# A change to a kernel

A Trainium2 kernel in raw Bass. Each change is traced through the code before it is run; then its result is given, and at the end why.

## The inputs

From the reference program:

~~~python
kernel_name = 'mk_macaron_d1_jaxref_r4_257eb4'
_drawn_inputs = setup_inputs
def setup_inputs(seed: int=0):
    np.random.seed(seed)
    _w = jnp.asarray
    def _L0_attn_setup():
        import jax, jax.numpy as jnp
        import numpy as np
        MASK_VAL = -1000000000.0
        D_MODEL = 256
        N_HEADS = 16
        key = jax.random.key(seed)
        ks = jax.random.split(key, 7)
        b, n, d = (2, 512, D_MODEL)
        def xavier(k, shape):
            fan_in, fan_out = (shape[1], shape[0])
            lim = float(np.sqrt(6.0 / (fan_in + fan_out)))
            return jax.random.uniform(k, shape, jnp.float32, -lim, lim)
        return {'x': jax.random.normal(ks[0], (b, n, d), jnp.float32), 'Wq': xavier(ks[1], (d, d)), 'bq': jnp.zeros((d,), jnp.float32), 'Wkv': xavier(ks[2], (2 * d, d)), 'bkv': jnp.zeros((2 * d,), jnp.float32), 'Wo': xavier(ks[3], (d, d)), 'bo': jnp.zeros((d,), jnp.float32)}
    _L0_attn_in = _L0_attn_setup()
    def _L0_ffn_setup():
        import jax, jax.numpy as jnp
        import numpy as np
        CAPACITY_FACTOR = 1.25
        key = jax.random.key(seed)
        ks = jax.random.split(key, 6)
        B, S, H, E = (4, 1024, 256, 8)
        scale = 1.0 / np.sqrt(H)
        return {'tokens': jax.random.normal(ks[0], (B, S, H), dtype=jnp.float32), 'gate_w': jax.random.normal(ks[1], (E, H), dtype=jnp.float32) * scale, 'w1': jax.random.normal(ks[2], (E, H, H), dtype=jnp.float32) * scale, 'b1': jax.random.normal(ks[3], (E, H), dtype=jnp.float32) * 0.01, 'w2': jax.random.normal(ks[4], (E, H, H), dtype=jnp.float32) * scale, 'b2': jax.random.normal(ks[5], (E, H), dtype=jnp.float32) * 0.01}
    _L0_ffn_in = _L0_ffn_setup()
    _d = {'L0_attn_x': _L0_attn_in['x'], 'L0_attn_Wq': _L0_attn_in['Wq'], 'L0_attn_bq': _L0_attn_in['bq'], 'L0_attn_Wkv': _L0_attn_in['Wkv'], 'L0_attn_bkv': _L0_attn_in['bkv'], 'L0_attn_Wo': _L0_attn_in['Wo'], 'L0_attn_bo': _L0_attn_in['bo'], 'L0_ffn_gate_w': _L0_ffn_in['gate_w'], 'L0_ffn_w1': _L0_ffn_in['w1'], 'L0_ffn_b1': _L0_ffn_in['b1'], 'L0_ffn_w2': _L0_ffn_in['w2'], 'L0_ffn_b2': _L0_ffn_in['b2']}
    _x0 = _d['L0_attn_x']
    _d['L0_attn_x'] = jax.random.normal(jax.random.fold_in(jax.random.key(seed), 1), (8, 1024, 256), dtype=_x0.dtype)
    del _x0
    return _d
def setup_inputs(seed=0):
    import zlib
    import numpy as np
    out = dict(_drawn_inputs(seed))
    spreads = {'L0_attn_bq': (0.0, 0.8), 'L0_attn_bkv': (0.0, 0.1), 'L0_attn_bo': (0.0, 0.1)}
    factors = {}
    for name, (base, spread) in spreads.items():
        noise = np.random.default_rng([zlib.crc32(name.encode()), seed]).standard_normal(out[name].shape)
        drawn = base * np.exp(spread * noise) if base else spread * noise
        out[name] = jnp.asarray(drawn.astype(out[name].dtype))
    for name, factor in factors.items():
        out[name] = (out[name] * factor).astype(out[name].dtype)
    return out
~~~

## The kernel

This version passes the check below. Parts that the changes do not touch are left out, as marked.

~~~python
import concourse.bass as bass
from concourse import mybir
from contextlib import ExitStack
FP32 = mybir.dt.float32
BF16 = mybir.dt.bfloat16
INT32 = mybir.dt.int32
ALU = mybir.AluOpType
ACT = mybir.ActivationFunctionType
AX = mybir.AxisListType
ADD_REDUCE = bass.bass_isa.ReduceOp.add
B, S, D = 8, 1024, 256
H, HD = 16, 16
HG, NG = 4, 4
P = 128
TB = S // P
NT = B * TB
DC = D // P
CW = 512
CT = CW // P
NCH = B * S // CW
TOP2_EARLY = (B - 1) * TB - CT
LOADS = 4
E = 8
CAP = int(1.25 * B * S / E)
EPS = 1e-5
KROWS = 6 * HD
MPARTS = 3
MROWS = MPARTS * HG
VW = HD + 1
BIG = 3.0e38
NU = 48
NGRP = NU // HG
RUNS = ((0, 3, 0), (3, 2, 1), (5, 1, 2))
STACK_DMAS = 2 * len(RUNS)
PLACE = {
    "v": (5, 9, 18, 21), "otr3": (1, 12), "qk3": (15, 24), "x_norm": (8, 24), "xt": (27, 30, 38, 44),
    "bo": (8, 20, 28, 36), "ont": (1, 10, 20, 30), "wo": (7, 16, 25, 36), "otr0": (13, 33), "qk0": (4, 23),
    "otr1": (0, 9), "qk1": (5, 26), "gate0": (4, 19, 23, 31, 43),
    "otr2": (1, 9), "qk2": (5, 22), "gate1": (4, 18, 26, 31, 37),
    "end": (24, 26, 29, 32, 35), "top2": 17,
    "mtr": (8, 7, 5, 7),
}
PROLOGUE_FIRST, PROLOGUE_STEP = 2, 9
NORM_STEP = 1
NORM_LAG = 9
Q2_LAG, Q3_LAG = 3, 5
MFIN_PARTS = 5
OEV_AT = 0
EARLY = 15
def group_shape(g):
    if g < CT:
        return 0, g, g * P, True
    jb = g - CT
    return 1, jb, max(0, jb - CT) * P, jb >= CT
def max_units():
    full = [(ib, h, 0, CW, False) for ib in range(CT, TB) for h in range(HG)]
    diag = [(ib, h, ib // CT * CW, (ib % CT + 1) * P, True) for ib in range(TB) for h in range(HG)]
    out = []
    for i, f in enumerate(full):
        out += [f, diag[2 * i], diag[2 * i + 1]]
    return out
MAX_UNITS = max_units()
def step_plan(hg, prev, nxt):
    extra = {}
    def put(u, *events):
        extra.setdefault(u, []).extend(events)
    def norm_jobs(kind, c, u):
        for t in range(CT):
            put(u + NORM_STEP * t, ("lnstat", kind, c, t))
            put(u + NORM_LAG + NORM_STEP * t, ("lnnorm", kind, c, t))
        put(u + NORM_STEP * CT - NORM_STEP + 1, ("lnaggr", kind, c))
    def project():
        hq = (hg + NG - 1) % NG
        for c, u in enumerate(PLACE[f"qk{hq}"]):
            put(u, ("use", "qk", hq, c))
            put(u + Q2_LAG, ("q2", hq, c))
            put(u + Q3_LAG, ("q3", hq, c))
    def heads_out():
        hq = (hg + NG - 1) % NG
        for c, u in enumerate(PLACE[f"otr{hq}"]):
            put(u, ("use", "otr", hq, c))
    def gate_jobs(c):
        norm, *units = PLACE[f"gate{c}"]
        norm_jobs("last", c, norm)
        for u, job in zip(units, (("xg", c, 0), ("xg", c, 1), ("lg", c), ("lt", c, "last"))):
            put(u, ("use",) + job)
# ... lines 87 to 107 left out
    if hg >= 2 and prev:
        gate_jobs(hg - 2)
    if hg == NG - 1 and not nxt:
        for u, job in zip(PLACE["end"], (("otr", 3, 0), ("ont", 0), ("wo", 0, "this"), ("ont", 1),
                                                 ("wo", 1, "this"))):
            put(u, ("use",) + job)
        norm_jobs("this", 0, NU - 1 - NORM_LAG - NORM_STEP * (CT - 1))
        put(PLACE["top2"], ("top2",))
    if hg < NG - 1 or nxt:
        for k in range(MFIN_PARTS):
            put(NU - EARLY + k, ("mfin", k))
        put(NU - EARLY + PLACE["mtr"][hg], ("use", "mtr", 0), ("use", "mtr", 1))
    plan = []
    for g in range(NGRP):
        for h in range(HG):
            plan.append(("st", g, h))
            if h == 0 and not (hg == 0 and not prev and g < 2):
                plan.append(("pv", (g - 2) % NGRP))
            if h == OEV_AT and g in (1, CT + 1) and not (hg == 0 and not prev and g == 1):
                plan.append(("oev", int(g == 1)))
            u = HG * g + h + EARLY
# ... lines 129 to 132 left out
    return [(hg,) + e for e in plan]
def batch_plan(prev, nxt):
    return [e for hg in range(NG) for e in step_plan(hg, prev, nxt)]
def prologue_plan():
    def project(hq, c):
        return [(3, "use", "qk", hq, c), (3, "q2", hq, c), (3, "q3", hq, c)]
    plan = project(0, 0) + project(0, 1) + [(3, "use", "v", j) for j in range(4)]
    halves = [(hq, c) for hq in range(1, NG) for c in range(2)]
    for u in range(NU + EARLY):
        if u == NU:
            plan += [(3, "mfin", k) for k in range(MFIN_PARTS)]
        plan.append((3, "s", 1 + u // NU, u % NU))
        for i, half in enumerate(halves):
            first = PROLOGUE_FIRST + i * PROLOGUE_STEP
            plan += [job for job, at in zip(project(*half), (first, first + 7, first + 9)) if at == u]
        if u == NU + 2:
            plan += [(3, "use", "mtr", 0), (3, "use", "mtr", 1)]
    return plan
def epilogue_plan():
    def use(*a):
        return (0, "use") + a
    def norm(c):
        return ([(0, "lnstat", "last", c, t) for t in range(CT)] + [(0, "lnaggr", "last", c)]
                + [(0, "lnnorm", "last", c, t) for t in range(CT)])
    plan = [(0, "pv", NGRP - 2), (0, "pv", NGRP - 1), (0, "oev", 1), use("xg", 0, 0), use("xg", 0, 1),
            use("otr", 3, 1), use("ont", 2), use("lg", 0), use("wo", 2, "last"), use("ont", 3),
            use("lt", 0, "last"), use("wo", 3, "last"), (0, "out")]
    return plan + norm(1) + [use("xg", 1, 0), use("xg", 1, 1), use("lg", 1), use("lt", 1, "last")]
BATCH = {"last": -1, "this": 0, "next": 1}
def count(plan, kind):
    return sum(e[1] == kind for e in plan)
def make_sections():
    before = {"use": 0, "lnaggr": NCH, "lnnorm": CT * NCH}
    out = []
    for plan, times, b in ((prologue_plan(), 1, -1), (batch_plan(False, True), 1, 0),
                           (batch_plan(True, True), B - 2, 1), (batch_plan(True, False), 1, B - 1),
                           (epilogue_plan(), 1, B)):
        out.append((plan, times, b, dict(before)))
        for k in before:
            before[k] += times * count(plan, k)
    return out, before
SECTIONS, COUNTS_AFTER = make_sections()
def walk(eng, handle):
    for plan, times, b0, start in SECTIONS:
        def events(b):
            seen = dict.fromkeys(start, 0)
            for hg, kind, *a in plan:
                def n(k, more=0):
                    if times == 1:
                        return start[k] + seen[k] + more
                    per = count(plan, k)
                    return b * per + (start[k] + seen[k] + more - per * b0)
                handle(b, n, hg, kind, *a)
                if kind in seen:
                    seen[kind] += 1
        if times == 1:
            events(b0)
        else:
            with eng.Fori(b0, b0 + times) as b:
                events(b)
def wait(eng, sem, value):
    if not isinstance(value, int) or value > 0:
        eng.wait_ge(sem, value)
def program(nc, x, wqk_t, wv_t, wo_t, bqk, bv, bo, gate_t, w1_t, b1, w2_t, b2, out):
    with ExitStack() as ctx:
        ctx.enter_context(nc.allow_non_contiguous_dma(reason="biases and gate columns"))
        def sb(name, shape, dt=FP32):
            return ctx.enter_context(nc.sbuf_tensor(name, shape, dt))
        def pb(name):
            return ctx.enter_context(nc.psum_tensor(name, [P, CW], FP32))
        def sem(name):
            return ctx.enter_context(nc.semaphore(name))
# ... lines 205 to 226 left out
        q_stack = sb("q_stack", [P, NG, HG, S], BF16)
        k_stack = sb("k_stack", [P, NG, HG, S], BF16)
        v_aug = sb("v_aug", [P, TB, H, VW])
        probs = sb("probs", [P, 2, HG, CW])
        o_raw = sb("o_raw", [P, S])
        sum_inv = sb("sum_inv", [P, CT * HG, 1])
        o_tok = sb("o_tok", [P, TB, D])
        o_t = sb("o_t", [P, DC, 2 * P])
        max_diag = sb("max_diag", [P, 2, HG, TB])
        max_full = sb("max_full", [P, 2, HG, CT])
        max_rest = sb("max_rest", [P, HG, TB])
        max_parts = sb("max_parts", [P, MPARTS, HG, TB], BF16)
        row_of_head = sb("row_of_head", [32, HG, 1], BF16)
        lg_t = sb("lg_t", [P, P])
        logits = sb("logits", [P, NT, E])
        rank = sb("rank", [P, 1, E])
        counts = sb("counts", [P, E])
        total = sb("total", [P, E])
        kept = sb("kept", [P, 1, E])
        any_kept = sb("any_kept", [P, 1])
        flag = sb("flag", [P, 1], INT32)
        def gate_tables(wide, narrow):
            return ([w[:, 0:NT * E].rearrange("p (t e) -> p t e", e=E) for w in wide]
                    + [narrow[:, i * NT:(i + 1) * NT].rearrange("p (t e) -> p t e", e=1) for i in range(2)])
# ... lines 251 to 266 left out
        misc = pb("misc")
        misc16 = misc[:, :].bitcast(BF16)
        gate_bank = ((*st_bank, s_bank[0]), (s_bank[1], s_bank[2], o_bank, misc))
        part_dram = nc.dram_tensor("part_dram", [NG, 2, 3, HG * HD, S], BF16, kind="Internal").ap()
# ... lines 271 to 277 left out
        misc_free = sem("misc_free")
# ... lines 279 to 285 left out
        stack_in = [sem(f"stack_in{i}") for i in range(NG)]
        st_full = sem("st_full")
        exp_done = sem("exp_done")
        sel_done = sem("sel_done")
        pv_done = sem("pv_done")
        o_out = sem("o_out")
        s_full = sem("s_full")
        max_done = sem("max_done")
        mparts_ready = sem("mparts_ready")
        max_rows_set = sem("max_rows_set")
        max_rows_ready = sem("max_rows_ready")
        bo_added = sem("bo_added")
        out_written = sem("out_written")
        counted = sem("counted")
        totalled = sem("totalled")
        flag_ready = sem("flag_ready")
        baton = [sem(f"baton{i}") for i in range(2)]
        moe_weights_in = [sem(f"moe_weights_in{i}") for i in range(2)]
        wait_passed = {name: sem(f"wait_passed_{name}") for name in ("sync", "gpsimd", "vector")}
        WEIGHT_DMAS = 6
        CONSTS = 2
        STACK_IN = 16 * STACK_DMAS
        GATE_TURNS, CHUNK_TURNS, EXPERT_TURNS = 3, 5, 5
        TURNS = CHUNK_TURNS + E * EXPERT_TURNS
        def lin(b, k, c):
            return b * k + c
        def passed(eng, name):
            eng.sem_inc(wait_passed[name], 1)
        def x_tiles(t0, n):
            return x_all[:, bass.ds(t0, n), :]
        def row_out(t, width):
            return misc[:, t * width:(t + 1) * width]
        def vector_stats(t, tile):
            nc.vector.bn_stats(stats[:, t, :], x_tiles(tile, 1)[:, 0, :])
        def vector_aggregate(eng):
            eng.drain()
            for t in range(CT):
                last = nc.vector.bn_aggr(mean_var[:, t, :], stats[:, t, :])
            return last
        def vector_normalise(t, tile, dst=xn):
            return nc.vector.tensor_scalar(dst[:, t, :], x_tiles(tile, 1)[:, 0, :], mean_var[:, t, 0:1],
                                           rstd[:, t:t + 1], ALU.subtract, ALU.mult)
        def pool_rstd(eng, fenced, value):
            nc.gpsimd.tensor_scalar_add(rstd[:, :], mean_var[:, :, 1], EPS).then_inc(fenced, 1)
            eng.wait_ge(fenced, value)
            return nc.gpsimd.tensor_tensor(rstd[:, :], rstd[:, :], neg_half[:, :], ALU.pow)
        rstd_sum = sem("rstd_sum")
# ... lines 333 to 338 left out
        def gate_xt_of(chunk, odd):
            if isinstance(chunk, int) and chunk < S // CW:
                return x_t[:, :, chunk * CW:(chunk + 1) * CW]
            return gate_xt[odd]
        def gate_pipeline(eng, stages, body):
            def peeled(i):
                body(i % LOADS, {k: i - k for k in range(stages) if 0 <= i - k < NCH})
            for i in range(LOADS):
                peeled(i)
            with eng.Fori(1, NCH // LOADS) as four:
                for slot in range(LOADS):
                    body(slot, {k: four * LOADS + (slot - k) for k in range(stages)})
            for i in range(NCH, NCH + stages - 1):
                peeled(i)
        moe_rstd_sum = [sem(f"moe_rstd_sum{i}") for i in range(2)]
        def tensor_gate_logits(bank, xt):
            for dc in range(DC):
                for t in range(CT):
                    last = nc.tensor.matmul(bank[32 * t:32 * t + 32, 0:P], w_gate[:, dc, :],
                                            xt[:, dc, t * P:(t + 1) * P], start=dc == 0, stop=dc == DC - 1)
            return last
        def tensor_transpose_tiles(dst, src, t0):
            for dc in range(DC):
                for t in range(2):
                    i = 2 * dc + t
                    last = nc.tensor.transpose(dst[:, i * P:(i + 1) * P],
                                               src[:, t0 + t, dc * P:(dc + 1) * P], ident[:, :])
            return last
        def pair_view(bank):
            return bank[:, :].rearrange("p (c t) -> p c t", c=DC)
        def logits_view(bank):
            return bank[:, 0:P].rearrange("p (t e) -> p t e", t=CT)[:, :, 0:E]
        def moe_value(c, e, turn):
            if e is None:
                return c * TURNS + (GATE_TURNS + turn)
            return c * TURNS + (e * EXPERT_TURNS + (GATE_TURNS + CHUNK_TURNS + turn))
# ... lines 375 to 396 left out
        def _(eng):
# ... lines 398 to 407 left out
            def moe_sync(layer):
                def expert(c, e):
                    eng.wait_ge(baton[layer], moe_value(c, e, 0))
                    passed(eng, "sync")
                    for dst, src in ((w1_e, w1_t[bass.ds(e, 1), :, :].rearrange("e (c p) f -> p (e c) f", p=P)),
                                     (w2_e, w2_t[bass.ds(e, 1), :, :].rearrange("e (c p) f -> p (e c) f", p=P)),
                                     (b1_e, b1[bass.ds(e, 1), :].rearrange("e (c p) -> p (e c)", p=P)),
                                     (b2_e, b2[bass.ds(e, 1), :].partition_broadcast(P))):
                        eng.dma_start(dst, src).then_inc(moe_weights_in[layer], 16)
                moe_experts(eng, layer, None, None, expert)
            def handle(b, n, hg, kind, *a):
                if kind == "q3":
                    hq, c = a
                    m = (4, hq if hg == 0 else hq + NG)
                    eng.wait_ge(part3_ready, lin(b, 2 * m[0], 2 * m[1] + c + 1))
                    passed(eng, "sync")
                    if c == 0:
                        wait(eng, stack_in[hq], lin(b, STACK_IN, 0 if hg == 0 else STACK_IN))
                    for qk in range(2):
                        eng.dma_start(part_dram[hq, qk, :, :, c * CW:(c + 1) * CW].rearrange("k p c -> p k c"),
                                      parts[qk * HG * HD:(qk + 1) * HG * HD, c, :, :]).then_inc(parts_out[c], 16)
                    if c == 1:
                        for half in range(2):
                            eng.wait_ge(parts_out[half], lin(b, 32 * m[0], 32 * m[1] + 32))
                            passed(eng, "sync")
                        wait(eng, pv_done, lin(b, NGRP * m[0], NGRP * (m[1] - 3)))
                        for r, times, part in RUNS:
                            rows = slice(r * HD, (r + times) * HD)
                            eng.dma_start(q_stack[rows, hq, :, :].rearrange("r h c -> r (h c)"),
                                          part_dram[hq, 0, 0:times, :, :].rearrange("k (d h) c -> (k d) (h c)", h=HG))\
                               .then_inc(stack_in[hq], 16)
                            eng.dma_start(k_stack[rows, hq, :, :].rearrange("r h c -> r (h c)"),
                                          part_dram[hq, 1, part, :, :].rearrange("(d h) c -> d (h c)", h=HG)
                                          .partition_broadcast(times)).then_inc(stack_in[hq], 16)
                elif kind == "out":
                    eng.wait_ge(misc_free, n("use", 1))
                    passed(eng, "sync")
                    eng.dma_start(out[bass.ds(b * TB - TB, TB), :, :].rearrange("t p d -> p t d"),
                                  x_tiles(b * TB - TB, TB)).then_inc(out_written, 16)
            moe_sync(0)
            walk(eng, handle)
            eng.wait_ge(out_written, 16 * B)
            moe_sync(1)
            with eng.If(eng.value_load(flag[0:1, 0:1], min_val=0, max_val=1) > 0):
# ... lines 452 to 456 left out
        def _(eng):
# ... lines 458 to 461 left out
            nc.gpsimd.memset(row_of_head[:, :, :], 0.0)
            nc.gpsimd.memset(qk_scale[:, :], 1.0).then_inc(consts_step, 1)
            eng.wait_ge(consts_step, 1)
            nc.gpsimd.affine_select(out=ident[:, :], in_=ident[:, :], compare_op=ALU.not_equal, fill=1.0,
                                    base=0, pattern=[[-1, P]], channel_multiplier=1)
            nc.gpsimd.affine_select(out=causal[:, CW - P:CW], in_=causal[:, CW - P:CW], compare_op=ALU.is_ge,
                                    fill=-BIG, base=0, pattern=[[-1, P]], channel_multiplier=1)
            nc.gpsimd.memset(qk_scale[0:HG * HD, :], HD ** -0.5)
            for e in range(E):
                nc.gpsimd.memset(rank[:, 0, e:e + 1], float(E - e))
            nc.gpsimd.memset(v_aug[:, :, :, HD:VW], 1.0).then_inc(consts_step, 1)
            eng.wait_ge(consts_step, 2)
            for k in range(MPARTS):
                nc.gpsimd.affine_select(out=row_of_head[:, :, :], in_=row_of_head[:, :, :],
                                        compare_op=ALU.not_equal, fill=1.0, base=-HG * k,
                                        pattern=[[-1, HG], [0, 1]], channel_multiplier=1).then_inc(max_rows_ready, 1)
                eng.wait_ge(max_rows_ready, k + 1)
            nc.gpsimd.tensor_copy(ident16[:, :], ident[:, :]).then_inc(consts_ready, 1)
            with eng.Fori(0, NCH) as c:
                eng.wait_ge(stats_ready, c + 1)
                passed(eng, "gpsimd")
                pool_rstd(eng, rstd_sum, c + 1).then_inc(rstd_ready, 1)
            def moe_pool(layer):
                eng.wait_ge(counted, layer + 1)
                nc.gpsimd.partition_all_reduce(total[:, :], counts[:, :], P, ADD_REDUCE).then_inc(totalled, 1)
                def chunk(c, i, turn):
                    eng.wait_ge(baton[layer], turn(1))
                    passed(eng, "gpsimd")
                    pool_rstd(eng, moe_rstd_sum[layer], i + 1).then_inc(baton[layer], 1)
                moe_experts(eng, layer, None, chunk, lambda c, e: eng.nop())
            def handle(b, n, hg, kind, *a):
                if kind == "st":
                    g, h = a
                    if h == HG - 1 and group_shape(g)[3]:
                        eng.wait_ge(exp_done, lin(b, NU * NG, NU * hg + HG * g + HG))
                        passed(eng, "gpsimd")
                        now = probs[:, g % 2, :, 0:P]
                        nc.gpsimd.affine_select(out=now, in_=now, compare_op=ALU.is_ge, fill=0.0, base=0,
                                                pattern=[[0, HG], [1, P]], channel_multiplier=-1)\
                            .then_inc(sel_done, 1)
                elif kind == "lnaggr":
                    eng.wait_ge(stats_ready, n("lnaggr", 1))
                    passed(eng, "gpsimd")
                    pool_rstd(eng, rstd_sum, n("lnaggr", 1)).then_inc(rstd_ready, 1)
                elif kind == "use" and a[0] == "qk":
                    hq, c = a[1:]
                    m = hq if hg == 0 else hq + NG
                    wait(eng, part3_ready, lin(b, 2 * NG, 2 * m + c))
                    eng.wait_ge(misc_free, n("use", 2))
                    nc.gpsimd.tensor_tensor(rest[:, :], qk32[:, :], parts[:, c, 0, :], ALU.subtract)\
                        .then_inc(rest_ready, 1)
                elif kind == "q3":
                    hq, c = a
                    m = hq if hg == 0 else hq + NG
                    eng.wait_ge(part2_ready, lin(b, 2 * NG, 2 * m + c + 1))
                    nc.gpsimd.tensor_tensor(parts[:, c, 2, :], rest[:, :], parts[:, c, 1, :], ALU.subtract)\
                        .then_inc(part3_ready, 1)
                elif kind == "bo":
                    eng.wait_ge(xn_ready, n("lnnorm"))
                    now = x_tiles(b * TB + 2 * a[0], 2)
                    nc.gpsimd.tensor_tensor(now, now, bo_row[:, :, :].to_broadcast([P, 2, D]), ALU.add)\
                        .then_inc(bo_added, 1)
            eng.wait_ge(rstd_ready, NCH)
            nc.gpsimd.sem_inc(misc_free, 1)
            eng.wait_ge(weights_in, 16 * WEIGHT_DMAS)
            eng.wait_ge(misc_free, 1)
            moe_pool(0)
            walk(eng, handle)
            moe_pool(1)
        @block.scalar
        def _(eng):
# ... lines 533 to 540 left out
            def gate_round(slot, chunk):
                odd = slot % 2
                if 0 in chunk:
                    wait(eng, gate_lg_full, chunk[0] - 1)
                    for j in range(2):
                        eng.wait_ge(gate_xt_full, chunk[0] * 2 + (j + 1))
                        nc.scalar.activation(gate_xt_of(chunk[0], odd)[:, :, 2 * j * P:2 * (j + 1) * P],
                                             pair_view(gate_bank[odd][j]), ACT.Copy).then_inc(gate_xt_taken, 1)
                if 1 in chunk:
                    eng.wait_ge(gate_lg_full, chunk[1] + 1)
                    wait(eng, gate_lt_full, chunk[1] - 1)
                    nc.scalar.activation(gate_lg[1 - odd], gate_bank[1 - odd][2][:, 0:P], ACT.Copy)\
                        .then_inc(gate_lg_taken, 1)
                if 2 in chunk:
                    eng.wait_ge(gate_lt_full, chunk[2] + 1)
                    nc.scalar.activation(logits[:, bass.ds(chunk[2] * CT, CT), :], logits_view(gate_bank[odd][3]),
                                         ACT.Copy).then_inc(gate_lt_taken, 1)
            eng.wait_ge(max_rows_ready, MPARTS)
            for hq in range(NG):
# ... lines 560 to 564 left out
                def gate():
                    eng.wait_ge(baton[layer], 1)
                    _, work, left, _, _ = tables[layer]
                    nc.scalar.activation(work, left, ACT.Exp).then_inc(baton[layer], 1)
                def chunk(c, i, turn):
                    eng.wait_ge(baton[layer], turn(4))
                    for dc in range(DC):
                        dst = xg_t[:, dc, :] if i is c else x_t[:, dc, c * CW:(c + 1) * CW]
                        last = nc.scalar.activation(dst, st_bank[dc][:, :], ACT.Copy)
                    last.then_inc(baton[layer], 1)
                def expert(c, e):
                    eng.wait_ge(baton[layer], moe_value(c, e, 1))
                    for fc in range(DC):
                        nc.scalar.activation(hidden[:, fc, :], st_bank[fc][:, :], ACT.Identity,
                                             bias=b1_e[:, fc:fc + 1])
                    eng.drain()
                    nc.scalar.activation(hidden_e, hidden, ACT.Exp, scale=-1.0).then_inc(baton[layer], 1)
                moe_experts(eng, layer, gate, chunk, expert)
            def evict(b, n, hg, what, *a):
# ... lines 584 to 586 left out
                if what == "v":
                    j = a[0]
                    nc.scalar.activation(v_aug[:, 2 * j:2 * j + 2, :, 0:HD],
                                         misc[:, :].rearrange("p (t h d) -> p t h d", t=2, d=HD), ACT.Copy)\
                        .then_inc(misc_free, 1)
                elif what == "qk":
                    hq, c = a
                    m = hq if hg == 0 else hq + NG
                    wait(eng, parts_out[c], lin(b, 32 * NG, 32 * m))
                    wait(eng, rest_ready, lin(b, 2 * NG, 2 * m + c))
                    for dst in (qk32[:, :], parts[:, c, 0, :]):
                        last = nc.scalar.activation(dst, misc[:, :], ACT.Identity, bias=qk_bias[:, hq:hq + 1],
                                                    scale=qk_scale[:, :])
                    last.then_inc(misc_free, 1)
                elif what == "xt":
                    c, j = a
                    t0 = c * CW + 2 * j * P
                    nc.scalar.activation(x_t[:, :, t0:t0 + 2 * P], pair_view(misc), ACT.Copy).then_inc(misc_free, 1)
                elif what == "xg":
                    j = a[1]
                    nc.scalar.activation(xg_t[:, :, 2 * j * P:2 * (j + 1) * P], pair_view(misc), ACT.Copy)\
                        .then_inc(misc_free, 1)
                elif what == "lg":
                    nc.scalar.activation(lg_t[:, :], misc[:, 0:P], ACT.Copy).then_inc(misc_free, 1)
                elif what == "lt":
                    nc.scalar.activation(logits[:, bass.ds(b * TB + (a[0] * CT + BATCH[a[1]] * TB), CT), :], logits_view(misc),
                                         ACT.Copy).then_inc(misc_free, 1)
                elif what == "ont":
                    for dc in range(DC):
                        last = nc.scalar.activation(o_t[:, dc, :], misc[:, dc * 2 * P:(dc + 1) * 2 * P],
                                                    ACT.Identity, bias=v_bias[:, dc:dc + 1])
                    last.then_inc(misc_free, 1)
                elif what == "mtr":
                    c, hm = a[0], (hg + 1) % NG
                    rows = slice(KROWS, KROWS + MROWS)
                    nc.scalar.activation(q_stack[rows, hm, :, c * CW:(c + 1) * CW],
                                         misc[rows, :].rearrange("p (o c) -> p o c", o=1)
                                         .to_broadcast([MROWS, HG, CW]), ACT.Copy)\
                        .then_inc(misc_free, 1)
                    eng.drain().then_inc(max_rows_set, 1)
            def handle(b, n, hg, kind, *a):
                if kind == "st":
                    g, h = a
                    u = HG * g + h
                    off = group_shape(g)[2]
                    if h == 0:
                        wait(eng, pv_done, lin(b, NGRP * NG, NGRP * hg + g - 1))
                    eng.wait_ge(st_full, lin(b, NU * NG, NU * hg + u + 1))
                    nc.scalar.activation(probs[:, g % 2, h, 0:CW - off], st_bank[u % 3][:, 0:CW - off], ACT.Exp)\
                        .then_inc(exp_done, 1)
                elif kind == "oev":
                    c = a[0]
                    eng.wait_ge(pv_done, lin(b, NGRP * NG, NGRP * hg + (CT, 0)[c]))
                    nc.scalar.activation(o_raw[:, c * CW:(c + 1) * CW], o_bank[:, :], ACT.Copy).then_inc(o_out, 1)
                elif kind == "use":
                    evict(b, n, hg, *a)
# ... lines 643 to 647 left out
        def _(eng):
            for bank in st_bank + s_bank + [o_bank, misc]:
                nc.vector.memset(bank[:, :], 0.0)
            eng.drain().then_inc(consts_ready, 1)
            def gate_round(slot, chunk):
                odd = slot % 2
                if 0 in chunk:
                    c = chunk[0]
                    eng.wait_ge(x_in[slot], (c - slot) * (16 // LOADS) + 16)
                    wait(eng, stats_ready, c)
                    for t in range(CT):
                        vector_stats(t, c * CT + t)
                if 1 in chunk:
                    c = chunk[1]
                    eng.wait_ge(rstd_ready, c + 1)
                    wait(eng, gate_xt_full, c * 2 - 2)
                    for t in range(CT):
                        vector_normalise(t, c * CT + t, gate_xn[1 - odd]).then_inc(xn_ready, 1)
# ... lines 666 to 704 left out
            def moe_vector(layer):
# ... lines 706 to 708 left out
                def gate():
# ... lines 710 to 723 left out
                    eng.drain()
                    vec.tensor_scalar(work, work, 0.5, None, ALU.mult).then_inc(baton[layer], 1)
                def chunk(c, i, turn):
                    eng.wait_ge(baton[layer], turn(0))
                    for t in range(CT):
                        vector_stats(t, c * CT + t)
                    vector_aggregate(eng).then_inc(baton[layer], 1)
                    eng.wait_ge(baton[layer], turn(2))
                    for t in range(CT):
                        last = vector_normalise(t, c * CT + t)
                    last.then_inc(baton[layer], 1)
                weight = work.rearrange("p t e -> p (t e)")
                def expert(c, e):
# ... lines 737 to 740 left out
                    eng.drain()
                    vec.tensor_tensor(hidden, hidden, hidden_e, ALU.mult).then_inc(baton[layer], 1)
                    eng.wait_ge(baton[layer], moe_value(c, e, 4))
                    for j in range(2):
# ... lines 745 to 750 left out
                        last = vec.scalar_tensor_tensor(out=tile, in0=y_e[:, t, :],
                                                        scalar=weight[:, bass.ds(c * (CT * E) + e + t * E, 1)],
                                                        in1=tile, op0=ALU.mult, op1=ALU.add)
                    last.then_inc(baton[layer], 1)
                moe_experts(eng, layer, gate, chunk, expert)
            def handle(b, n, hg, kind, *a):
                if kind == "s":
                    ahead, u = a
                    ib, h, j0, width, diag = MAX_UNITS[u]
                    eng.wait_ge(s_full, lin(b, NU * NG, NU * (hg + ahead) + u + 1))
                    if diag:
                        passed(eng, "vector")
                    bank = s_bank[u % 3][:, 0:width]
                    if diag:
                        nc.vector.tensor_tensor_reduce(out=bank, in0=bank, in1=causal[:, CW - width:CW],
                                                       scale=1.0, scalar=-BIG, op0=ALU.add, op1=ALU.max,
                                                       accum_out=max_diag[:, (hg + ahead) % 2, h, ib:ib + 1]).then_inc(max_done, 1)
                    else:
                        nc.vector.tensor_reduce(max_full[:, (hg + ahead) % 2, h, ib - CT:ib - CT + 1], bank, AX.X, ALU.max)\
                            .then_inc(max_done, 1)
                elif kind == "mfin":
                    step = (hg + 1) % 2
                    mx, rest_of = max_diag[:, step, :, :], max_rest[:, :, :]
                    eng.drain()
                    if a[0] == 0:
                        late = max_diag[:, step, :, CT:TB]
                        nc.vector.tensor_tensor(late, late, max_full[:, step, :, :], ALU.max)
                    elif a[0] == 1:
                        nc.vector.tensor_scalar(max_parts[:, 0, :, :], mx, -1.0, None, ALU.mult)
                    elif a[0] == 2:
                        nc.vector.scalar_tensor_tensor(out=rest_of, in0=mx, scalar=-1.0,
                                                       in1=max_parts[:, 0, :, :], op0=ALU.mult, op1=ALU.subtract)
                    elif a[0] == 3:
                        nc.vector.tensor_copy(max_parts[:, 1, :, :], rest_of)
                    else:
                        nc.vector.tensor_tensor(max_parts[:, 2, :, :], rest_of, max_parts[:, 1, :, :],
                                                ALU.subtract).then_inc(mparts_ready, 1)
                elif kind in ("lnstat", "lnnorm"):
                    what, c, t = a
                    tile = lin(b, TB, BATCH[what] * TB + c * CT + t)
                    if kind == "lnstat":
                        if t == 0:
                            eng.drain()
                        vector_stats(t, tile)
                    else:
                        if t == 0:
# ... lines 797 to 801 left out
                elif kind == "top2":
                    eng.wait_ge(misc_free, n("use", 1))
                    top2(1, 0, TOP2_EARLY)
                elif kind == "q2":
                    hq, c = a
                    m = hq if hg == 0 else hq + NG
                    eng.wait_ge(rest_ready, lin(b, 2 * NG, 2 * m + c + 1))
                    nc.vector.tensor_copy(parts[:, c, 1, :], rest[:, :]).then_inc(part2_ready, 1)
                elif kind == "use" and a[0] == "otr":
                    hq, c = a[1:]
# ... lines 812 to 815 left out
                    nc.vector.tensor_tensor(
# ... lines 817 to 819 left out
                        sum_inv[:, :, :].to_broadcast([P, CT * HG, HD])
                        .rearrange("p (t h) d -> p t h d", t=CT), ALU.mult).then_inc(misc_free, 1)
                elif kind == "use" and a[0] == "wo":
                    j, what = a[1:]
                    eng.wait_ge(misc_full, n("use", 1))
                    eng.wait_ge(bo_added, lin(b, 4, j + 1 + BATCH[what] * 4))
                    now = x_tiles(b * TB + (2 * j + BATCH[what] * TB), 2)
                    nc.vector.tensor_tensor(now, misc[:, :].rearrange("p (t d) -> p t d", t=2), now, ALU.add)\
                        .then_inc(misc_free, 1)
            eng.wait_ge(gate_lt_taken, NCH)
            top2(0, 0, NT)
# ... lines 831 to 838 left out
        def _(eng):
# ... lines 840 to 859 left out
                def chunk(c, i, turn):
                    eng.wait_ge(baton[layer], turn(3))
                    for t in range(CT):
                        for dc in range(DC):
                            last = nc.tensor.transpose(st_bank[dc][:, t * P:(t + 1) * P],
                                                       xn[:, t, dc * P:(dc + 1) * P], ident[:, :])
                    last.then_inc(baton[layer], 1)
# ... lines 867 to 882 left out
            def fill(b, n, hg, what, *a):
                wait(eng, misc_free, n("use", 1))
                if what == "v":
                    for t in range(2):
# ... lines 887 to 902 left out
                elif what == "otr":
                    hq, c = a
                    own = hq == hg
                    eng.wait_ge(o_out, lin(b, 2 * NG, 2 * (hg + own) + c - 1))
                    for t in range(CT):
                        t0 = c * CW + t * P
                        last = nc.tensor.transpose(misc[:, t * P:(t + 1) * P], o_raw[:, t0:t0 + P], ident[:, :])
                elif what == "ont":
                    last = tensor_transpose_tiles(misc, o_tok, 2 * a[0])
                elif what == "wo":
                    for t in range(2):
                        for dc in range(DC):
                            last = nc.tensor.matmul(misc[:, t * D:(t + 1) * D], o_t[:, dc, t * P:(t + 1) * P],
                                                    w_o[:, dc, :], start=dc == 0, stop=dc == DC - 1)
                elif what == "mtr":
                    c = a[0]
                    eng.wait_ge(mparts_ready, lin(b, NG, hg + 2))
                    for t in range(CT):
                        last = nc.tensor.matmul(misc[KROWS:KROWS + MROWS, t * P:(t + 1) * P],
                                                max_parts[:, :, :, :].rearrange("p k h t -> p (k h) t")[:, :, c * CT + t],
                                                ident16[:, :], start=True, stop=True)
                last.then_inc(misc_full, 1)
            def handle(b, n, hg, kind, *a):
                if kind == "st":
                    g, h = a
                    qc, jb, off, _ = group_shape(g)
                    u = HG * g + h
                    if u == 0:
                        eng.wait_ge(stack_in[hg], lin(b, STACK_IN, STACK_IN))
                        eng.wait_ge(max_rows_set, lin(b, 2 * NG, 2 * hg + 2))
                    wait(eng, exp_done, lin(b, NU * NG, NU * hg + u - 2))
                    nc.tensor.matmul(st_bank[u % 3][:, 0:CW - off],
                                     k_stack[0:KROWS + MROWS, hg, h, jb * P:(jb + 1) * P],
                                     q_stack[0:KROWS + MROWS, hg, h, qc * CW + off:(qc + 1) * CW],
                                     start=True, stop=True).then_inc(st_full, 1)
                elif kind == "s":
                    ahead, u = a
                    hm = (hg + ahead) % NG
                    ib, h, j0, width, _ = MAX_UNITS[u]
                    if u == 0:
                        eng.wait_ge(stack_in[hm], lin(b, STACK_IN, STACK_IN * (1 + (hg + ahead) // NG)))
                    wait(eng, max_done, lin(b, NU * NG, NU * (hg + ahead) + u - 2))
                    nc.tensor.matmul(s_bank[u % 3][:, 0:width], q_stack[0:KROWS, hm, h, ib * P:(ib + 1) * P],
                                     k_stack[0:KROWS, hm, h, j0:j0 + width], start=True, stop=True)\
                        .then_inc(s_full, 1)
                elif kind == "pv":
                    g = a[0]
                    back = g >= NGRP - 2
                    of = hg - back
                    _, jb, off, diag = group_shape(g)
                    if g == 0:
                        wait(eng, o_out, lin(b, 2 * NG, 2 * hg))
                    if g == CT:
                        eng.wait_ge(o_out, lin(b, 2 * NG, 2 * hg + 1))
                    if hg == 0 and not back and jb % 2 == 0 and diag:
                        eng.wait_ge(misc_free, n("use", 1))
                    if diag:
                        eng.wait_ge(sel_done, lin(b, 8 * NG, 8 * of + (g if g < CT else g - CT) + 1))
                    else:
                        eng.wait_ge(exp_done, lin(b, NU * NG, NU * of + HG * g + HG))
                    for h in range(HG):
                        last = nc.tensor.matmul(o_bank[32 * h:32 * h + VW, off:CW],
                                                v_aug[:, jb, of % NG * HG + h, :],
                                                probs[:, g % 2, h, 0:CW - off], start=g in (0, CT),
                                                stop=g in (CT - 1, NGRP - 1))
                    last.then_inc(pv_done, 1)
                elif kind == "use":
                    fill(b, n, hg, *a)
# ... lines 971 to 975 left out
_OUT_SHAPE = (NT, P, D)
def kernel(L0_attn_x, L0_attn_Wq, L0_attn_bq, L0_attn_Wkv, L0_attn_bkv, L0_attn_Wo, L0_attn_bo,
# ... lines 978 to 981 left out
    def grouped(q, k):
        parts = [p.reshape(p.shape[:-1] + (NG, HG, HD)).swapaxes(-1, -2).reshape(p.shape[:-1] + (NG, HG * HD))
                 for p in (q, k)]
        return np.concatenate(parts, axis=-1)
# ... lines 986 to 1004 left out
    args = [nc.dram_tensor(n, v.shape, mybir.dt.from_np(v.dtype), kind="ExternalInput").ap()
            for n, v in arrays.items()]
    out = nc.dram_tensor("out", _OUT_SHAPE, FP32, kind="ExternalOutput").ap()
# ... lines 1008 to 1011 left out
~~~

## The check

Each version is built for the chip and then run in the instruction-level simulator with its race detector on. The run must end, and the outputs must be finite and agree with the reference within bounds. A version can fail by a data race, a semaphore race, a deadlock, NaN or inf, wrong values, a read of memory that it has not written, or a refusal by the build. The simulator fills memory that was never written with NaN and refuses most reads of bytes that still belong to an earlier tile. The race detector takes semaphore waits and drains, with what follows from them, as order. Queue order serves between TensorE's matmuls and transposes, except in the row-tile case below; on another engine it does not order a compute instruction's write after an earlier compute instruction's read, whatever the distance. It also counts as data races, when nothing orders them, two engines on one PSUM bank and 32-partition quadrant, reads included; two matmuls from different row tiles of one tiling mode into one bank and quadrant; and two Pool instructions in which different Q7 cores both read or both write the same 16 partitions, the cores being counted from each operand's start partition. A wait on an engine's compute instruction covers its earlier compute instructions. Most reads of SBUF or PSUM bytes last written under another tensor's name are refused, padding included.

## Change 1, to the kernel above

~~~diff
--- before.py
+++ after.py
@@ -38,15 +38,16 @@
     "otr1": (0, 9), "qk1": (5, 26), "gate0": (4, 19, 23, 31, 43),
     "otr2": (1, 9), "qk2": (5, 22), "gate1": (4, 18, 26, 31, 37),
     "end": (24, 26, 29, 32, 35), "top2": 17,
-    "mtr": (8, 7, 5, 7),
+    "mtr": ((34, 46), (40, 46), (14, 46), (14, 46)),
 }
-PROLOGUE_FIRST, PROLOGUE_STEP = 2, 9
+PROLOGUE_FIRST, PROLOGUE_STEP = 2, 8
 NORM_STEP = 1
 NORM_LAG = 9
 Q2_LAG, Q3_LAG = 3, 5
-MFIN_PARTS = 5
+MFIN_LAG = 4
+MFIN_STEPS = (3, 3)
 OEV_AT = 0
-EARLY = 15
+EARLY = 8
 def group_shape(g):
     if g < CT:
         return 0, g, g * P, True
@@ -55,11 +56,12 @@
 def max_units():
     full = [(ib, h, 0, CW, False) for ib in range(CT, TB) for h in range(HG)]
     diag = [(ib, h, ib // CT * CW, (ib % CT + 1) * P, True) for ib in range(TB) for h in range(HG)]
-    out = []
-    for i, f in enumerate(full):
-        out += [f, diag[2 * i], diag[2 * i + 1]]
+    out = diag[:len(full)]
+    for f, d in zip(full, diag[len(full):]):
+        out += [f, d]
     return out
 MAX_UNITS = max_units()
+CHUNK_UNITS = (CT * HG, NU)
 def step_plan(hg, prev, nxt):
     extra = {}
     def put(u, *events):
@@ -114,9 +116,12 @@
         norm_jobs("this", 0, NU - 1 - NORM_LAG - NORM_STEP * (CT - 1))
         put(PLACE["top2"], ("top2",))
     if hg < NG - 1 or nxt:
-        for k in range(MFIN_PARTS):
-            put(NU - EARLY + k, ("mfin", k))
-        put(NU - EARLY + PLACE["mtr"][hg], ("use", "mtr", 0), ("use", "mtr", 1))
+        put(NU - EARLY + 1, ("mjoin",))
+        for c in range(2):
+            at = PLACE["mtr"][hg][c]
+            put(CHUNK_UNITS[c] - EARLY - 1 + MFIN_LAG, ("mfin", c))
+            put(at, ("use", "mtr", c))
+            put(at + 1, ("mcopy", c))
     plan = []
     for g in range(NGRP):
         for h in range(HG):
@@ -139,14 +144,15 @@
     plan = project(0, 0) + project(0, 1) + [(3, "use", "v", j) for j in range(4)]
     halves = [(hq, c) for hq in range(1, NG) for c in range(2)]
     for u in range(NU + EARLY):
-        if u == NU:
-            plan += [(3, "mfin", k) for k in range(MFIN_PARTS)]
         plan.append((3, "s", 1 + u // NU, u % NU))
         for i, half in enumerate(halves):
             first = PROLOGUE_FIRST + i * PROLOGUE_STEP
             plan += [job for job, at in zip(project(*half), (first, first + 7, first + 9)) if at == u]
-        if u == NU + 2:
-            plan += [(3, "use", "mtr", 0), (3, "use", "mtr", 1)]
+        for c in range(2):
+            if u == CHUNK_UNITS[c] + 1:
+                plan += [(3, "mjoin")] * c + [(3, "mfin", c)]
+            if u == CHUNK_UNITS[c] + 4:
+                plan += [(3, "use", "mtr", c), (3, "mcopy", c)]
     return plan
 def epilogue_plan():
     def use(*a):
@@ -234,7 +240,7 @@
         o_t = sb("o_t", [P, DC, 2 * P])
         max_diag = sb("max_diag", [P, 2, HG, TB])
         max_full = sb("max_full", [P, 2, HG, CT])
-        max_rest = sb("max_rest", [P, HG, TB])
+        max_rest = sb("max_rest", [P, HG, CT])
         max_parts = sb("max_parts", [P, MPARTS, HG, TB], BF16)
         row_of_head = sb("row_of_head", [32, HG, 1], BF16)
         lg_t = sb("lg_t", [P, P])
@@ -292,6 +298,8 @@
         s_full = sem("s_full")
         max_done = sem("max_done")
         mparts_ready = sem("mparts_ready")
+        max_joined = sem("max_joined")
+        mfin_step = sem("mfin_step")
         max_rows_set = sem("max_rows_set")
         max_rows_ready = sem("max_rows_ready")
         bo_added = sem("bo_added")
@@ -473,7 +481,7 @@
             eng.wait_ge(consts_step, 2)
             for k in range(MPARTS):
                 nc.gpsimd.affine_select(out=row_of_head[:, :, :], in_=row_of_head[:, :, :],
-                                        compare_op=ALU.not_equal, fill=1.0, base=-HG * k,
+                                        compare_op=ALU.not_equal, fill=-1.0, base=-HG * k,
                                         pattern=[[-1, HG], [0, 1]], channel_multiplier=1).then_inc(max_rows_ready, 1)
                 eng.wait_ge(max_rows_ready, k + 1)
             nc.gpsimd.tensor_copy(ident16[:, :], ident[:, :]).then_inc(consts_ready, 1)
@@ -516,6 +524,36 @@
                     eng.wait_ge(part2_ready, lin(b, 2 * NG, 2 * m + c + 1))
                     nc.gpsimd.tensor_tensor(parts[:, c, 2, :], rest[:, :], parts[:, c, 1, :], ALU.subtract)\
                         .then_inc(part3_ready, 1)
+                elif kind == "mfin":
+                    c, step = a[0], (hg + 1) % 2
+                    tiles = slice(c * CT, (c + 1) * CT)
+                    mx = max_diag[:, step, :, tiles]
+                    if c == 0:
+                        eng.wait_ge(max_done, lin(b, NU * NG, NU * (hg + 1) + CHUNK_UNITS[c]))
+                    else:
+                        eng.wait_ge(max_joined, lin(b, NG, hg + 2))
+                    passed(eng, "gpsimd")
+                    def fenced(k):
+                        eng.wait_ge(mfin_step, lin(b, sum(MFIN_STEPS) * NG,
+                                                   sum(MFIN_STEPS) * (hg + 1) + c * MFIN_STEPS[0] + k))
+                        passed(eng, "gpsimd")
+                    nc.gpsimd.tensor_copy(max_parts[:, 0, :, tiles], mx).then_inc(mfin_step, 1)
+                    fenced(1)
+                    nc.gpsimd.tensor_tensor(max_rest[:, :, :], mx, max_parts[:, 0, :, tiles], ALU.subtract)\
+                        .then_inc(mfin_step, 1)
+                    fenced(2)
+                    nc.gpsimd.tensor_copy(max_parts[:, 1, :, tiles], max_rest[:, :, :]).then_inc(mfin_step, 1)
+                    fenced(3)
+                    nc.gpsimd.tensor_tensor(max_parts[:, 2, :, tiles], max_rest[:, :, :],
+                                            max_parts[:, 1, :, tiles], ALU.subtract).then_inc(mparts_ready, 1)
+                elif kind == "mcopy":
+                    c, hm = a[0], (hg + 1) % NG
+                    rows, cols = slice(KROWS, KROWS + MROWS), slice(c * CW, (c + 1) * CW)
+                    eng.wait_ge(misc_free, n("use", 1))
+                    passed(eng, "gpsimd")
+                    nc.gpsimd.tensor_copy(q_stack[rows, hm, 1:HG, cols],
+                                          q_stack[rows, hm, 0:1, cols].to_broadcast([MROWS, HG - 1, CW]))\
+                        .then_inc(max_rows_set, 1)
                 elif kind == "bo":
                     eng.wait_ge(xn_ready, n("lnnorm"))
                     now = x_tiles(b * TB + 2 * a[0], 2)
@@ -619,11 +657,8 @@
                 elif what == "mtr":
                     c, hm = a[0], (hg + 1) % NG
                     rows = slice(KROWS, KROWS + MROWS)
-                    nc.scalar.activation(q_stack[rows, hm, :, c * CW:(c + 1) * CW],
-                                         misc[rows, :].rearrange("p (o c) -> p o c", o=1)
-                                         .to_broadcast([MROWS, HG, CW]), ACT.Copy)\
+                    nc.scalar.activation(q_stack[rows, hm, 0, c * CW:(c + 1) * CW], misc[rows, :], ACT.Copy)\
                         .then_inc(misc_free, 1)
-                    eng.drain().then_inc(max_rows_set, 1)
             def handle(b, n, hg, kind, *a):
                 if kind == "st":
                     g, h = a
@@ -757,6 +792,8 @@
                 if kind == "s":
                     ahead, u = a
                     ib, h, j0, width, diag = MAX_UNITS[u]
+                    if u == 0:
+                        wait(eng, mparts_ready, lin(b, 2 * NG, 2 * (hg + ahead - 1)))
                     eng.wait_ge(s_full, lin(b, NU * NG, NU * (hg + ahead) + u + 1))
                     if diag:
                         passed(eng, "vector")
@@ -768,23 +805,11 @@
                     else:
                         nc.vector.tensor_reduce(max_full[:, (hg + ahead) % 2, h, ib - CT:ib - CT + 1], bank, AX.X, ALU.max)\
                             .then_inc(max_done, 1)
-                elif kind == "mfin":
+                elif kind == "mjoin":
                     step = (hg + 1) % 2
-                    mx, rest_of = max_diag[:, step, :, :], max_rest[:, :, :]
-                    eng.drain()
-                    if a[0] == 0:
-                        late = max_diag[:, step, :, CT:TB]
-                        nc.vector.tensor_tensor(late, late, max_full[:, step, :, :], ALU.max)
-                    elif a[0] == 1:
-                        nc.vector.tensor_scalar(max_parts[:, 0, :, :], mx, -1.0, None, ALU.mult)
-                    elif a[0] == 2:
-                        nc.vector.scalar_tensor_tensor(out=rest_of, in0=mx, scalar=-1.0,
-                                                       in1=max_parts[:, 0, :, :], op0=ALU.mult, op1=ALU.subtract)
-                    elif a[0] == 3:
-                        nc.vector.tensor_copy(max_parts[:, 1, :, :], rest_of)
-                    else:
-                        nc.vector.tensor_tensor(max_parts[:, 2, :, :], rest_of, max_parts[:, 1, :, :],
-                                                ALU.subtract).then_inc(mparts_ready, 1)
+                    late = max_diag[:, step, :, CT:TB]
+                    eng.drain()
+                    nc.vector.tensor_tensor(late, late, max_full[:, step, :, :], ALU.max).then_inc(max_joined, 1)
                 elif kind in ("lnstat", "lnnorm"):
                     what, c, t = a
                     tile = lin(b, TB, BATCH[what] * TB + c * CT + t)
@@ -916,7 +941,7 @@
                                                     w_o[:, dc, :], start=dc == 0, stop=dc == DC - 1)
                 elif what == "mtr":
                     c = a[0]
-                    eng.wait_ge(mparts_ready, lin(b, NG, hg + 2))
+                    eng.wait_ge(mparts_ready, lin(b, 2 * NG, 2 * (hg + 1) + c + 1))
                     for t in range(CT):
                         last = nc.tensor.matmul(misc[KROWS:KROWS + MROWS, t * P:(t + 1) * P],
                                                 max_parts[:, :, :, :].rearrange("p k h t -> p (k h) t")[:, :, c * CT + t],
@@ -929,7 +954,8 @@
                     u = HG * g + h
                     if u == 0:
                         eng.wait_ge(stack_in[hg], lin(b, STACK_IN, STACK_IN))
-                        eng.wait_ge(max_rows_set, lin(b, 2 * NG, 2 * hg + 2))
+                    if u % CHUNK_UNITS[0] == 0 and u <= CHUNK_UNITS[0]:
+                        eng.wait_ge(max_rows_set, lin(b, 2 * NG, 2 * hg + 1 + u // CHUNK_UNITS[0]))
                     wait(eng, exp_done, lin(b, NU * NG, NU * hg + u - 2))
                     nc.tensor.matmul(st_bank[u % 3][:, 0:CW - off],
                                      k_stack[0:KROWS + MROWS, hg, h, jb * P:(jb + 1) * P],
~~~

### Trace

1. The diff, in order.
 - `PLACE["mtr"]` becomes a pair per `hg`. `PROLOGUE_STEP` is 8 and `EARLY` is 8. `MFIN_LAG` and `MFIN_STEPS` are new.
 - `MAX_UNITS` is reordered and `CHUNK_UNITS = (16, 48)` is added.
 - `step_plan` and `prologue_plan` place `mjoin`, `mfin c`, `use mtr c` and `mcopy c`.
 - `max_rest` shrinks to `[P, HG, CT]`. `max_joined` and `mfin_step` are new semaphores.
 - `row_of_head` is filled with -1.0.
 - Pool gains `mfin` (four ops) and `mcopy` (q_stack rows 96 to 107).
 - The scalar `mtr` evicts only head 0, and its drain is gone.
 - Vector gains a wait on `mparts_ready` at `u == 0`, and `mfin` becomes `mjoin`.
 - The tensor waits in `mtr` and `st` change.

2. Unit order. `diag` has 32 entries and `full` has 16. `out` is the first 16 diagonals (ib 0 to 3), then 16 pairs (f, d) for ib 4 to 7, 48 in all. Chunk 0 therefore depends on units 0 to 15 only, which matches `CHUNK_UNITS[0] = 16`.

3. Slots. `s` at slot v appears to handle unit v+8 (the line is partly left out).
 - `mfin 0` is at 16-8-1+4 = 11, after unit 15 at slot 7. `mjoin` is at 41, after unit 47 at slot 39. `mfin 1` is at 43.
 - `mtr 0` is at 34, 40, 14 or 14, and `mtr 1` at 46. The `mcopy` slots are one later, at most 47.
 - Prologue: the loop runs u = 0 to 55. The last projection is at 42+9 = 51. `mfin 0` is at 17, `mtr 0` and `mcopy 0` at 20, `mjoin` and `mfin 1` at 49, `mtr 1` at 52. All fit.

4. Do the semaphore values agree? In the prologue b = -1 and hg = 3.
 - `max_done`: -192 + 192 + 16 = 16.
 - `max_joined`: -4 + 5 = 1.
 - `mfin_step`: -24 + 24 + 3c + k, with three increments per chunk.
 - `mparts_ready` for `mtr`: -8 + 8 + c + 1.
 - At b = 0, hg = 0, `st` waits for `max_rows_set` 1 at u = 0 and 2 at u = 16, where group 4 starts chunk 1; the prologue supplies both.
 - At b = 1, hg = 2 the values are 8 + 5 and 8 + 6, against 2 for the prologue plus two for each of the six earlier steps = 14. These agree.

5. Sign. Parts now hold +max and the k rows hold -1, so the dot product still subtracts the maximum. The three in-place `affine_select` calls fill p = h + 4k as before. Whether scalar copies `row_of_head` into k_stack lies in lines left out, but its wait on `max_rows_ready` is unchanged.

6. Could Vector overwrite maxima that Pool still reads? `s` for group G reuses buffer G%2 and first waits for `mparts_ready` 2(G-1), that is, both chunks of group G-2. Pool's two reads of `mx` are fenced before the op that increments. `max_full`, read by `mjoin`, is covered through `max_joined`. `mjoin` writes tiles 4 to 7 while `mfin 0` reads tiles 0 to 3, so these are disjoint.

7. `max_rest` is reused by both chunks on Pool, where queue order does not order a write after a read. Between `mfin 0` and `mfin 1` stands `mcopy 0`, whose `misc_free` wait follows the scalar evict, then `misc_full`, then the tensor `mtr`, then `mparts_ready`. The last reader is therefore ordered. The same chain covers the tensor read of `max_parts` before the next `mfin c`. Inside `mfin`, `fenced(1)` to `fenced(3)` close each read after write.

8. q_stack rows. Scalar writes head 0, `mcopy` waits `misc_free >= n("use", 1)`, which covers that evict, and Tensor waits `max_rows_set`. The earlier reads of the rows were waited on by scalar through `st_full`. Stack DMAs touch rows 0 to 95 only. The removed scalar drain served `max_rows_set`, which is now incremented by Pool.

9. Deadlock? Pool at slot 43 needs Vector slot 41, which needs tensor `s` up to 41. Tensor `pv(8)` at slot 40 needs Pool's select at slot 35, which is earlier. `mcopy` needs an evict one slot earlier. No cycle appears in the printed lines.

10. Is `mcopy` legal beside other Pool work? Its operands start at partition 96 and span 12 rows, bf16 in SBUF, no PSUM. The other printed walk operands on Pool start at partition 0. The check counts Q7 cores from each operand's start partition, so core 0 reads and writes partitions 96 to 111 in `mcopy`, while in a full 128-partition operation core 6 does. Two such instructions with no order between them count as a data race; the rule names partitions, not bytes. The Trainium skill's GPSIMD page says consecutive Pool instructions are not a barrier between Q7 cores, so queue position does not help. It describes fixed core ownership for ordinary compute, but the check's detector counts from the start.

11. Which waits surround the first `mcopy`? In the prologue, i = 1 gives first = 10, hence `q3` at u = 19: `nc.gpsimd.tensor_tensor(parts[:, c, 2, :], rest[:, :], parts[:, c, 1, :], ALU.subtract)` increments `part3_ready`. At u = 20 Pool runs `mcopy 0`, after only `eng.wait_ge(misc_free, n("use", 1))`. That chain is the scalar evict of `mtr`, the tensor `mtr`, and `mparts_ready` = 1 from `mfin 0` at u = 17. None of these waits on this `part3_ready`; sync does, but its DMA is not in the chain. So `q3` core 6 and `mcopy` core 0 both read, and both write, partitions 96 to 111 without order.

12. After it, the next Pool operation is the `qk` subtract at u = 26. It waits on `part3_ready` and `misc_free`, and `misc_free` does not follow `mcopy`; its `max_rows_set` is first waited by `st` at u = 0. In the steps the pattern returns: with hg = 0 the select at slot 35 increments `sel_done`, `mcopy 0` in that slot does not wait for it, and the select at slot 39 waits only `exp_done`. `passed` only increments a semaphore that no printed line waits on.

13. Could the rule need shared bytes? Then no other Pool instruction touches q_stack and `mcopy` would be clean. But two reads of the same bytes would be no hazard, so the wording points to 16-partition groups, as with PSUM banks.

14. Weighing. Values, counts, buffers and waits on data close. The remaining fault is `mcopy` starting at partition 96 between Pool operations starting at 0, met first in the prologue at `q3` and `mcopy 0`. The forecast is a data race, with doubt only about whether the rule needs shared bytes.

Verdict before the run: it fails with a data race (chance of passing: 33 in 100).

### Result

The version deadlocked.

~~~text
DeadlockException: Deadlock detected!
simulate(): machine quiescent with 7 timeline(s) still parked — deadlock:
  Core 0: PL waits for an instruction of its own.
  The program has branches, so an instruction said to be still to come may never run.
  Core 0: PL is stuck at I-776 (EventSemaphore, just before kernel.py:519): part3_ready (Sem116) is 2 and must be >= 3. PL I-779 (TensorTensor, kernel.py:525) would add 1, but comes 2 instructions after this wait, on the same engine; 21 more instructions would add to it.
  Core 0: SP is stuck at I-230 (EventSemaphore, just before kernel.py:435): part3_ready (Sem116) is 2 and must be >= 3. PL I-779 (TensorTensor, kernel.py:525) would add 1, but comes 2 instructions after I-776, where PL is stuck; 21 more instructions would add to it.
  Core 0: ACT is stuck at I-2508 (EventSemaphore, just before kernel.py:636): parts_out0 (Sem117) is 32 and must be >= 64. SP I-231 (DMACopy, kernel.py:435) would add 16, but comes 1 instruction after I-230, where SP is stuck; 21 more instructions would add to it.
  Core 0: PE is stuck at I-10497 (EventSemaphore, just before kernel.py:946): misc_free (Sem110) is 9 and must be >= 10. ACT I-2510 (Activation, kernel.py:636) would add 1, but comes 2 instructions after I-2508, where ACT is stuck; 131 more instructions would add to it.
  Core 0: DVE is stuck at I-6449 (TensorCopy, kernel.py:834): rest_ready (Sem114) is 3 and must be >= 4. PL I-777 (TensorTensor, kernel.py:519) would add 1, but comes 1 instruction after I-776, where PL is stuck; 20 more instructions would add to it.
~~~

## Trying a fix

Pool (PL) waits at I-776 for `part3_ready` >= 3, while its own I-779, two instructions later, would supply the third increment. In the prologue, `project` runs at `first`, `first + 7` and `first + 9`. The change cut `PROLOGUE_STEP` from 9 to 8. Half (1, 0) starts at 2, so its `q3` falls at 11, but the `qk` use of half (1, 1) falls at 10 and waits for -8 + 2 * 5 + 1 = 3. Constants and hq 0 gave only 2. SP waits for the same third increment; ACT, PE and DVE queue behind. A repair has to put each `q3` no later than the next half's `qk`. Restoring step 9 would place the last `q3` at 56, past a loop that now ends at 55, so the lag must shrink to 8.

~~~diff
--- before.py
+++ after.py
@@ -148,5 +148,5 @@
         for i, half in enumerate(halves):
             first = PROLOGUE_FIRST + i * PROLOGUE_STEP
-            plan += [job for job, at in zip(project(*half), (first, first + 7, first + 9)) if at == u]
+            plan += [job for job, at in zip(project(*half), (first, first + 7, first + 8)) if at == u]
         for c in range(2):
             if u == CHUNK_UNITS[c] + 1:
~~~

With lag 8, `q3` of one half and `qk` of the next share a slot, and the loop over `halves` lists the earlier half first. `q2` stays one slot ahead, and the last `q3` is at 50, so no count is lost. The deadlock should go. The risk it hid is the trace's doubt about `mcopy` at partition 96 beside Pool operations starting at 0, which this patch leaves in place; whether the detector asks for shared bytes decides it. Chance of passing: 57 in 100.

The patched version failed with a data race.

~~~text
RaceCondition: Serialization hazard (Pool instruction with Q7 core 6 reading SBUF partitions 96-111 then Pool instruction with Q7 core 0 reading SBUF partitions 96-111): the earlier instruction is Pool instruction #91 and engine Pool is only synchronized with Pool instructions through #90 when the current instruction issues; two Q7 cores both reading, or both writing, the same 16 SBUF partitions at the same time can corrupt data and hang the Pool engine (seen on trn2 hardware). Make the Pool engine wait for the earlier instruction's completion before it issues the current one.
Earlier instruction:
I-796 :  PL TensorTensor wait:S[misc_free]>=10 out=[dt.float32@rest_set:[[512, 128], [1, 512]]] in=[dt.float32@qk32_set:[[512, 128], [1, 512]], dt.bfloat16@parts_set:[[3072, 128], [1, 512]]] op=AluOpType.subtract  update:S[rest_ready]++1
Current instruction:
[cut]
~~~

### A second try, on top of the first

The first fault is gone: the run got past the third `part3_ready`. Another that it hid now shows, the one steps 10 to 12 of the trace describe, at a neighbouring pair. The message is cut before it names the current instruction; by the core numbers it is likely `mcopy 0` of the prologue, at u = 20. The earlier one is I-796, the `qk` subtract of a full tile, likely at u = 18, where core 6 serves partitions 96 to 111. `mcopy` starts at partition 96, so core 0 serves them, and its `misc_free` wait follows from nothing that waits on I-796's `rest_ready`. The next Pool operation is as loose behind `mcopy`. A repair that keeps the copy on Pool as it is has to order both sides, at every `mcopy`; fencing in `mcopy` itself covers all neighbours.

~~~diff
--- before.py
+++ after.py
@@ -301,4 +301,5 @@
         max_joined = sem("max_joined")
         mfin_step = sem("mfin_step")
+        pool_idle = sem("pool_idle")
         max_rows_set = sem("max_rows_set")
         max_rows_ready = sem("max_rows_ready")
@@ -550,9 +551,15 @@
                     c, hm = a[0], (hg + 1) % NG
                     rows, cols = slice(KROWS, KROWS + MROWS), slice(c * CW, (c + 1) * CW)
+                    turn = lin(b, 2 * NG, 2 * (hg + 1) + c + 1)
                     eng.wait_ge(misc_free, n("use", 1))
+                    passed(eng, "gpsimd")
+                    eng.drain().then_inc(pool_idle, 1)
+                    eng.wait_ge(pool_idle, turn)
                     passed(eng, "gpsimd")
                     nc.gpsimd.tensor_copy(q_stack[rows, hm, 1:HG, cols],
                                           q_stack[rows, hm, 0:1, cols].to_broadcast([MROWS, HG - 1, CW]))\
                         .then_inc(max_rows_set, 1)
+                    eng.wait_ge(max_rows_set, turn)
+                    passed(eng, "gpsimd")
                 elif kind == "bo":
                     eng.wait_ge(xn_ready, n("lnnorm"))
~~~

The drain and the wait on its increment finish every earlier Pool operation before `mcopy`; the wait on `max_rows_set` finishes `mcopy` before the next one. Both counts rise once per `mcopy`: 1 and 2 in the prologue, then two per step, as `turn` gives. Both waits depend only on Pool instructions already issued, so no new cycle arises. What remains is a fault in the later steps that neither run reached, or one in a left-out line. Chance of passing: 77 in 100.

The patched version passed the check.

The passing run confirms the lag of 8 and the two fences together, without separating the drain from the wait on `pool_idle`; the patched version was not run on a chip. Both faults are cured: `mcopy` no longer overlaps its Pool neighbours. "so the lag must shrink to 8" is too strong: a lag of 7, or `PROLOGUE_FIRST` 1 with step 9 (last `q3` at 55), fits too. "Constants and hq 0 gave only 2" is loose: in the printed lines only `q3` adds to `part3_ready`, and the 2 are the two `q3` of hq 0. Which Pool instruction the second message stopped at was inferred.

## Why change 1 failed

Two rules decide the case. The first comes from the code and the message: an engine cannot pass a wait whose only missing increments come later in its own instruction stream. At step 9 the `q3` of one half and the `use qk` of the next fell in the same slot, and the loop over `halves` put the `q3` first; that protected these lines before the change.

The second is the check's: two Pool instructions in which different Q7 cores both read, or both write, the same 16 partitions need an order made by a wait or a drain, even where they share no bytes. Before the change the printed Pool operands all started at partition 0, so each core kept its own partitions; the scalar engine wrote the rows from 96.

A chip would hang on the first: the order is in the program, and the Trainium skill's PSUM page calls the GpSimd queue strict FIFO. The second is a real hazard on trn2.

The trace in hindsight. Step 9 is wrong: "No cycle appears in the printed lines." It compared only a few engine pairs in the steady steps. Step 3 counted the last projection, 42+9 = 51, as fitting, but never set `first + 9` of one half beside `first + 8`, the next half's start. Step 11 placed a `q3` at u = 19 without noting the `use qk` at 18, which stands before it and waits for its increment. Step 14's "Values, counts, buffers and waits on data close" is therefore false, and the forecast had the failure right but named a fault that the first run did not reach.

That fault was real. Once the deadlock was gone, the second run stopped on the Pool race of steps 10 to 12, with the `qk` subtract as the earlier instruction in place of the `q3` of step 11. Counting cores from start partition 96 was right, and step 13's reading of its doubt held: `qk32` and `parts` share no bytes with `q_stack`. "The remaining fault" in step 14 should have been one of two.

To carry over. When a change shortens the spacing of software-pipelined jobs, compare each job's last offset with the next job's first, and check that an engine's wait on the previous job's increment still comes after that increment in its own stream. One fault found does not end the search: a deadlock can hide a race behind it.
